# A change to a kernel

A Trainium2 kernel in raw Bass. Each change is traced through the code before it is run; then its result is given, and at the end why.

## The inputs

From the reference program:

~~~python
kernel_name = 'mk_xattn_ffn_d2_seqx_r4_fa2ed1'
~~~

The reference program's inputs, by name, type and shape:

~~~text
x: float32 [4, 1024, 256]
ctx_768: float32 [4, 77, 192]
mask_BxS2_bk0: bool [4, 77]
mask_BxS2_bf1: bool [4, 77]
L0_xattn_ln_x_g: float32 [192]
L0_xattn_ln_x_b: float32 [192]
L0_xattn_ln_l_g: float32 [256]
L0_xattn_ln_l_b: float32 [256]
L0_xattn_qn_g: float32 [64]
L0_xattn_kn_g: float32 [64]
L0_xattn_Wq: float32 [256, 256]
L0_xattn_Wkv: float32 [512, 192]
L0_xattn_Wlkv: float32 [512, 256]
L0_xattn_Wo: float32 [256, 256]
L0_xattn_bo: float32 [256]
L0_ffn_router_w: float32 [8, 256]
L0_ffn_w1: float32 [8, 1024, 256]
L0_ffn_b1: float32 [8, 1024]
L0_ffn_w2: float32 [8, 256, 1024]
L0_ffn_b2: float32 [8, 256]
L1_xattn_Wq: float32 [256, 256]
L1_xattn_Wk: float32 [192, 256]
L1_xattn_Wv: float32 [192, 256]
L1_xattn_Wo: float32 [256, 256]
L1_ffn_gate_w: float32 [256, 8]
L1_ffn_w1: float32 [8, 256, 512]
L1_ffn_w2: float32 [8, 256, 512]
L1_ffn_w3: float32 [8, 512, 256]
~~~

## The kernel

This version passes the check below. Parts that the changes do not touch are left out, as marked.

~~~python
from contextlib import ExitStack
import concourse.bass as bass
from concourse import mybir
F32 = mybir.dt.float32
F16 = mybir.dt.float16
I32 = mybir.dt.int32
U32 = mybir.dt.uint32
U8 = mybir.dt.uint8
ALU = mybir.AluOpType
ACT = mybir.ActivationFunctionType
AX = mybir.AxisListType
P = 128
B = 4
S = 1024
T = B * S // P
TB = S // P
D = 256
# ... lines 18 to 27 left out
E = 8
F0, F1 = 1024, 512
WS = 64.0
class Names:
    pass
class Mem:
    def __init__(self, nc, stack):
        self.nc, self.stack, self.own = nc, stack, []
    def sb(self, name, shape, dt=F32):
        return self.stack.enter_context(self.nc.sbuf_tensor(name, shape, dt))
    def ps(self, name, shape, dt=F32):
        return self.stack.enter_context(self.nc.psum_tensor(name, shape, dt))
    def sem(self, name):
        handle = self.nc.alloc_semaphore(name=name)
        self.own.append(handle)
        return handle
# ... lines 44 to 61 left out
    g.expert = mem.sb("expert", [1, NT], I32)
    g.slot_token = mem.sb("slot_token", [P, BLOCKS], U32)
    g.slot_weight = mem.sb("slot_weight", [P, BLOCKS])
# ... lines 65 to 74 left out
def attention0_inputs(nc, g, a):
    with ExitStack() as st:
# ... lines 77 to 100 left out
        own = m.sb("own", [P, 8])
# ... lines 102 to 110 left out
        hi_done, kt_done, kt_ev = m.sem("c_hi"), m.sem("c_ktd"), m.sem("c_ktev")
# ... lines 112 to 116 left out
        def _(sp):
# ... lines 118 to 131 left out
        def _(act):
# ... lines 133 to 151 left out
            act.activation(lnT[:, 0], tr[:, 2, 0:B * M].rearrange("p (b m) -> p b m", b=B), ACT.Identity,
                           bias=bx[:, 0:1], scale=gx[:, 0:1]).then_inc(ev, 1)
# ... lines 154 to 173 left out
        def _(pool):
# ... lines 175 to 198 left out
        def _(dve):
# ... lines 200 to 262 left out
        def _(pe):
# ... lines 264 to 308 left out
def summarise(dve, g, run, t0, t1, twice):
    seen = 7 * (run - 1)
    tmp, ve = g.stat_tmp[:, :, t0:t1], g.stat_ve[:, t0:t1]
    stats, steps = g.stats[:, t0:t1, :], g.stat_steps
# ... lines 313 to 326 left out
def attention0(nc, g, a):
# ... lines 328 to 331 left out
    EACH = TB * B // E
    with ExitStack() as st:
# ... lines 334 to 341 left out
        hl = m.sb("hl0", [P, 2, 2, 2 * H0, HD0], F16)
# ... lines 343 to 350 left out
        raw = m.sb("w_raw0", [P, 2, PIECE])
        split = m.sb("w_split0", [P, 2, 2, PIECE], F16)
# ... lines 353 to 362 left out
        py = hi[:, 1, :].rearrange("p (c d) -> p c d", c=2)
# ... lines 364 to 367 left out
        hi_done, lo_done, t3_done, e3_done = m.sem("l_hi"), m.sem("l_lo"), m.sem("l_t3"), m.sem("l_e3")
# ... lines 369 to 372 left out
        w_ld, w_kept = ([m.sem(f"a_{n}{i}") for i in range(2)] for n in ("w_ld", "w_kept"))
        w_hi, w_lo = m.sem("a_w_hi"), m.sem("a_w_lo")
# ... lines 375 to 378 left out
        def _(sp):
# ... lines 380 to 388 left out
            def fetch(j):
                src, first = g.pieces[0][j % EACH]
                fetched = src(j // EACH)
                sp.dma_start(raw[:, j % 2:j % 2 + 1, :].rearrange("p o (k n) -> p (o k) n", k=fetched.shape[1]), fetched
                             ).then_inc(w_ld[j % 2], 16)
# ... lines 394 to 427 left out
        def _(pe):
# ... lines 429 to 462 left out
            def scores(b, n):
                u, k = divmod(n, KT)
                half, pair = divmod(u, 2)
# ... lines 466 to 512 left out
            def body(b, more):
                first = b * TB
                pipeline([(lambda l: turn_z(first, l), 0, 2), (lambda l: project(first, l), 1, 2),
                          (lambda l: turn_parts(first, l), 4, 0), (lambda l: l >= TB - 2 and scores(b, l - TB + 2), 3, 0)])
                for n in range(STEPS):
                    if n % 2 == 0:
                        if n:
                            scores(b, n + 1)
                        if n + 2 < STEPS:
                            scores(b, n + 2)
                    values(b, n)
                    u, k = divmod(n, KT)
                    if u > 0 and k == 1:
                        denominators(b, u - 1)
                    if u == 2 and k == 6:
                        output(b, 0)
                if more:
                    turn_z(first + TB, 0)
                denominators(b, UNITS - 1)
                if more:
                    turn_z(first + TB, 1)
                    pe.wait_ge(o_done, UNITS * b + UNITS - 1)
                    project(first + TB, 0)
                output(b, 1)
                if more:
                    project(first + TB, 1)
                pe.wait_ge(x_done, UNITS * b + UNITS)
# ... lines 540 to 545 left out
        def _(act):
            def gain_and_shift(first, l):
# ... lines 548 to 551 left out
                for k in range(2):
                    last = act.activation(lnT[:, i, k, :], zT[:, k, :], ACT.Identity, bias=bl[:, k:k + 1],
                                          scale=gl[:, k:k + 1])
# ... lines 555 to 562 left out
            def high(first, l):
                t, i = first + l, l % 2
                act.wait_ge(n_done, t + 1)
                if l >= 2:
                    act.wait_ge(t3_done, t - 1)
                act.copy(hl[:, i, 0], qk[:, i]).then_inc(hi_done, 1)
# ... lines 569 to 572 left out
            def weight_high(b, q):
                act.wait_ge(w_ld[q % 2], 16 * (TB // 2) * b + 16 * (q // 2) + 16)
                act.wait_ge(w_kept[q % 2], 16 * (TB // 2) * b + 16 * (q // 2) + 16)
                act.mul(split[:, q % 2, 0, :], raw[:, q % 2, :], WS).then_inc(w_hi, 1)
            def exponentials(b, n):
# ... lines 578 to 588 left out
                bias = g.shift[:, B:B + 1] if k < TB else cshift[:]
                act.activation(pr[0:r, n % 4], sc[0:r, n % 2], ACT.Exp, bias=bias).then_inc(e_done, 1)
# ... lines 591 to 595 left out
            def body(b, more):
                first = b * TB
                pipeline([(lambda l: high(first, l), 3, 0), (lambda l: gain_and_shift(first, l), 0, 2),
                          (lambda l: squares(first, l), 1, 2), (lambda l: parts_out(first, l), 4, 0),
                          (lambda l: l % 2 and weight_high(b, l // 2), 1, 0),
                          (lambda l: l >= TB - 2 and exponentials(b, l - TB + 2), 4, 0)])
                for n in range(2, STEPS):
                    exponentials(b, n)
                if more:
                    head(first + TB)
# ... lines 606 to 621 left out
        def _(pool):
# ... lines 623 to 628 left out
            with pool.Fori(0, B) as b:
                pool.wait_ge(mm_done, b * TB + 1)
                pool.tensor_copy(cshift[:], g.shift[0:M, bass.ds(b, 1)]).then_inc(vc_done, 1)
                pool.tensor_copy(kT[:, :, :, S:S + M], g.kctx[:, :, bass.ds(2 * b, 2), 0:M]).then_inc(vc_done, 1)
                pool.tensor_copy(v[0:M, TB, :], g.vctx[:, bass.ds(b, 1), :].rearrange("p o d -> p (o d)")).then_inc(vc_done, 1)
# ... lines 634 to 638 left out
        def _(dve):
            def center(first, l):
# ... lines 641 to 643 left out
                dve.tensor_scalar(z[:, i:i + 1, :], g.x[:, bass.ds(t, 1), :], g.mean[:, bass.ds(t, 1)],
                                  g.rstd[:, bass.ds(t, 1)], ALU.subtract, ALU.mult).then_inc(z_done, 1)
# ... lines 646 to 652 left out
            def norm(first, l):
                t, i = first + l, l % 2
                dve.wait_ge(rn_done, t + 1)
                if l >= 2:
                    dve.wait_ge(hi_done, t - 1)
# ... lines 658 to 664 left out
            def low(first, l):
                t, i = first + l, l % 2
                dve.wait_ge(hi_done, t + 1)
                dve.tensor_tensor(hl[:, i, 1], qk[:, i], hl[:, i, 0], ALU.subtract).then_inc(lo_done, 1)
            def normalise(b, u):
                half, pair = divmod(u, 2)
# ... lines 671 to 686 left out
            def weight_low(b, q):
                dve.wait_ge(w_hi, TB * b + q + 1)
                dve.scalar_tensor_tensor(split[:, q % 2, 1, :], raw[:, q % 2, :], WS, split[:, q % 2, 0, :],
                                         ALU.mult, ALU.subtract).then_inc(w_lo, 1)
            def body(b, more):
                first = b * TB
                pipeline([(lambda l: center(first, l), -1, 2), (lambda l: low(first, l), 3, 0),
                          (lambda l: norm(first, l), 2, 0), (lambda l: sums(first, l), 1, 0), (lambda l: l % 2 and weight_low(b, l // 2), 1, 0)])
                if not more:
                    dve.wait_ge(st_done, LAST)
                    summarise(dve, g, 2, 0, LAST, False)
                for n in range(STEPS):
                    u, k = divmod(n, KT)
                    sum_up(dve, b, n)
                    if u > 0 and k == 2:
                        normalise(b, u - 1)
                    if k == 6:
                        weight_low(b, 4 + u)
                    if u == 2 and k == 7:
                        residual(b, 0)
                if more:
                    center(first + TB, 0)
                    center(first + TB, 1)
                normalise(b, UNITS - 1)
                residual(b, 1)
            center(0, 0)
            center(0, 1)
            batches(dve, body)
            dve.wait_ge(st_done, T)
def hold(eng, g, sem, value):
    eng.wait_ge(sem, value)
    eng.wait_ge(g.consts, 4)
C = 2
BLOCKS = (2 * B * S + E * (P - 1)) // P
PAIRS = (2 * B * S // P - E) // C
# ... lines 722 to 727 stand in the diff
def bring_home(eng, g, layer, e):
    if e > 0:
        eng.wait_ge(g.w_home[layer], 32 * e)
    first = 0
    for home in g.homes:
        n = home.shape[3]
        eng.dma_start(home[:, :, e, :], g.parts[layer][:, :, e, first:first + n]).then_inc(g.w_home[layer], 16)
        first += n
def route(nc, g, layer):
# ... lines 737 to 740 left out
    with ExitStack() as st:
        m = Mem(nc, st)
        nm = g.name
        z = m.sb(nm("z"), [P, R, D])
        parts = g.x[:].bitcast(F16)
# ... lines 746 to 748 left out
        zTs = m.sb(nm("zTs"), [P, 2, 2, P])
# ... lines 750 to 752 left out
        tiles = m.sb(nm("tiles"), [P, NT, E])
        after, ecol, odd_col = m.sb(nm("after"), [P, NT, E]), m.sb(nm("ecol"), [P, NT]), m.sb(nm("odd_col"), [P, NT])
        lanes = m.sb(nm("lanes"), [P, P])
        blocks = m.sb(nm("blocks"), [P, BLOCKS])
# ... lines 757 to 762 left out
        slot, lane, place, block_of, low8, token, share = (m.sb(nm(f"s{i}"), [P, 2, T]) for i in range(7))
# ... lines 764 to 768 left out
        pz = [m.ps(nm(f"pz{i}"), [P, 4, P]) for i in range(2)]
# ... lines 770 to 773 left out
        z_done, hi_done, lo_done = m.sem(nm("z_")), m.sem(nm("hi")), m.sem(nm("lo"))
# ... lines 775 to 784 left out
        def _(sp):
            def store(b):
                sp.wait_ge(lo_done, TB * (b + 1))
                sp.dma_start(g.zrows[b * S:(b + 1) * S, :].rearrange("(t p) d -> p t d", p=P),
                             parts[:, b * TB:(b + 1) * TB, :]).then_inc(stored, 16)
# ... lines 790 to 797 left out
        def _(pool):
# ... lines 799 to 810 left out
        def _(pe):
# ... lines 812 to 846 left out
        def _(act):
            def copy_out(t):
# ... lines 849 to 851 left out
                act.copy(zTs[:, t % 2], pz[t % 2][:, 0:2, :]).then_inc(ev, 1)
            def token_high(t):
                if t % TB == 0:
                    act.wait_ge(g.x_home, 16 * (B * layer + t // TB + 1))
                act.copy(parts[:, t, 0:D], z[:, t % R, :]).then_inc(hi_done, 1)
# ... lines 857 to 869 left out
            for n in range(0, SETS, 2):
                if n:
                    act.wait_ge(lane_act, n // 2)
                for w in range(WAYS):
                    c = n * WAYS + w
                    last = act.activation(apart[:, w, :], lanes[:], ACT.Abs,
                                          bias=lane[:].rearrange("p k t -> p (k t)")[:, c:c + 1])
# ... lines 877 to 880 left out
                act.activation(lane_hot[0][:], apart[:], ACT.Relu, bias=g.ones[:, 0:1], scale=-1.0).then_inc(lane_act, 1)
# ... lines 882 to 886 left out
        def _(dve):
            def center(t):
                if t >= R:
                    dve.wait_ge(t_done, t - R + 1)
                dve.tensor_scalar(z[:, t % R, :], g.x[:, t, :], g.mean[:, t:t + 1], g.rstd[:, t:t + 1],
                                  ALU.subtract, ALU.mult).then_inc(z_done, 1)
            def token_low(t):
                dve.wait_ge(hi_done, t + 1)
                dve.tensor_tensor(parts[:, t, D:2 * D], z[:, t % R, :], parts[:, t, 0:D], ALU.subtract
                                  ).then_inc(lo_done, 1)
# ... lines 897 to 901 left out
            def choose(b):
# ... lines 903 to 921 left out
                dve.tensor_tensor(sm[:, ts], m1[:, ts], m0[:, ts], ALU.subtract).then_inc(shifted, 1)
# ... lines 923 to 933 left out
            for t in range(T):
                token_low(t)
                if t + R < T:
                    dve.wait_ge(lo_done, t + 1)
# ... lines 938 to 986 left out
            def same_block(n):
# ... lines 988 to 991 left out
                if n % 2:
                    dve.tensor_tensor(lane_hot[1][:], per_lane(lanes, P), per_column(place, n, P), ALU.is_equal
                                      ).then_inc(lane_dve, 1)
            same_block(0)
            for i in range(SETS):
                hot = block_hot[i % 2]
                dve.wait_ge(same_done, i + 1)
                dve.tensor_tensor(hot[:, :, 1, :], hot[:, :, 0, :], per_column(share, i, BLOCKS), ALU.mult
# ... lines 1000 to 1006 left out
            step(dve.tensor_tensor(after[:], tiles[:], over_t(odd_end[:], NT), ALU.is_ge))
            step(dve.tensor_reduce(odd_col[:], after[:], AX.X, ALU.add))
            step(dve.tensor_scalar(odd_col[:], odd_col[:], float(E - 1), None, ALU.min))
            step(dve.tensor_tensor(tiles[:], tiles[:], over_t(pair_end[:], NT), ALU.is_ge))
            step(dve.tensor_reduce(ecol[:], tiles[:], AX.X, ALU.add))
            step(dve.scalar_tensor_tensor(ecol[:], ecol[:], float(E), ecol[:], ALU.is_lt, ALU.mult))
            step(dve.tensor_tensor(ecol[:], ecol[:], odd_col[:], ALU.add))
            step(dve.tensor_copy(g.expert[:], ecol[0:1, :]))
            dve.wait_ge(inv_done, COLS)
            step(dve.tensor_tensor(g.slot_token[:], pinv[:, 0:BLOCKS], spare[:, 0:BLOCKS], ALU.add))
            step(dve.tensor_copy(g.slot_weight[:], pinv[:, BLOCKS:2 * BLOCKS]))
# ... lines 1018 to 1028 stand in the diff
        zt = m.sb(nm("zt"), [P, 2, C, 2 * D], F16)
        zTs = m.sb(nm("zTt"), [P, 2, 4, C * P], F16)
        h32 = m.sb(nm("h32"), [P, 2, C * C * P])
        gt = m.sb(nm("g32"), [P, 2, C * C * P]) if layer else None
        hh = m.sb(nm("hh"), [P, 2, NF, C * P], F16)
        hl = m.sb(nm("hl"), [P, 2, NF, C * P], F16)
        ysb = m.sb(nm("ysb"), [P, 2, C, D])
        if layer == 0:
# ... lines 1037 to 1050 stand in the diff
            w_hi, w_lo = m.sem("x_w_hi"), m.sem("x_w_lo")
        g_done = m.sem_if(layer == 1, nm("gd"))
        up_done, act_done = m.sem(nm("up")), m.sem(nm("act"))
        hi_done, lo_done, dn_done, yev = m.sem(nm("hid")), m.sem(nm("lod")), m.sem(nm("dn")), m.sem(nm("yev"))
# ... lines 1055 to 1111 stand in the diff
                gather(i)
            for i in range(NT):
                if i + 3 < NT:
# ... lines 1115 to 1174 stand in the diff
            e = {i: expert_of(pe, i) for i in range(2)}
            turn(0)
            turn(1)
            up(0, e[0])
            for i in range(NT):
                if i + 1 < NT:
# ... lines 1181 to 1335 stand in the diff
    LAG = 4
    SLOT = 4
    C = 4
    SUMMARY = TB + LAG + 3
    with ExitStack() as st:
        m = Mem(nc, st)
        z = m.sb("z1", [P, 2, D])
        zT = m.sb("zT1", [P, 2, P])
        qT = m.sb("qT1", [P, 2, P])
# ... lines 1345 to 1356 left out
        psc = m.ps("psc1", [P, C, 512])
        pt = m.ps("pt1", [M, 2, 4, P])
        front = m.ps("front1", [P, 4, P])
        back = m.ps("back1", [P, 512])
        z_done, t_done, zT_ev, q_done, q_ev = (m.sem("b_" + n) for n in ("z", "t", "zTev", "q", "qev"))
        s_done, add_done, max_done, sub_done, e_done = (m.sem("b_" + n) for n in ("s", "add", "max", "sub", "e"))
        sum_done, r_done, n_done = (m.sem("b_" + n) for n in ("sum", "r", "n"))
# ... lines 1364 to 1367 left out
        ld = [m.sem(f"b_ld{i}") for i in range(2)]
# ... lines 1369 to 1371 left out
        def steps(eng, body):
            head = LAG + 1
            for c in range(-3, head):
                body(0, 0, c, lambda x: 0 <= x)
            with eng.Fori(0, B - 2) as n:
                for r in range(TB):
                    body(n * TB, n, head + r, lambda x: True)
            for c in range(head, 2 * TB + LAG + 2):
                body((B - 2) * TB, B - 2, c, lambda x: x < 2 * TB)
        @block.sync
        def _(sp):
            src = g.rows[0][0:B * S, :].rearrange("(t p) d -> p t d", p=P)
            for r in range(2):
                sp.dma_start(g.x[:, r:r + 1, :], src[:, r:r + 1, :]).then_inc(ld[r], 16)
            with sp.Fori(1, T // 2) as n:
                for r in range(2):
                    sp.wait_ge(ld[r], 16 * n)
                    sp.dma_start(g.x[:, bass.ds(2 * n + r, 1), :], src[:, bass.ds(2 * n + r, 1), :]).then_inc(ld[r], 16)
            for r in range(2):
                sp.wait_ge(ld[r], 16 * (T // 2))
# ... lines 1392 to 1397 left out
        def _(pe):
# ... lines 1399 to 1402 left out
            def body(base, b0, c, live):
# ... lines 1404 to 1468 left out
        def _(act):
            act.dma_start(at.wq[:], a["Wq1"].rearrange("(k p) n -> p k n", p=P)).then_inc(ld_q, 16)
            act.dma_start(at.k[:], g.second[0]).then_inc(ld_k, 16)
            act.dma_start(at.bias[:], g.second[2]).then_inc(ld_k, 16)
            act.dma_start(at.v[:], g.second[1]).then_inc(ld_v, 16)
            act.dma_start(at.wo[:], a["Wo1"].rearrange("(k p) n -> p k n", p=P)).then_inc(ld_o, 16)
            def body(base, b0, c, live):
                if live(c) and c % TB == 0:
                    if c > 0:
                        act.wait_ge(s_done, base + c)
                    else:
                        act.wait_ge(ld_k, 32)
                    act.copy(keys[:].rearrange("p (n h) o m -> p n h o m", n=1),
                             at.k[:, bass.ds(b0 + c // TB, 1)]).then_inc(k_done, 1)
                if live(c):
                    t = base + c
                    act.wait_ge(t_done, t + 1)
                    act.copy(zT[:], front[:, 0:2, :]).then_inc(zT_ev, 1)
                d = c - LAG
                if live(d):
                    t = base + d
                    for n in range(4):
                        act.wait_ge(pt_done, 4 * t + n + 1)
                        act.copy(pT[:, d % 2, 4 * n:4 * n + 4, :], pt[:, n % 2]).then_inc(pt_ev, 1)
                if live(c):
                    t = base + c
                    act.wait_ge(q_done, t + 1)
                    act.copy(qT[:], front[:, 2:4, :]).then_inc(q_ev, 1)
                if live(d):
                    act.wait_ge(o_done, base + d + 1)
                    act.copy(oT[:].rearrange("p n t -> p (n t)"), back[:, 0:2 * P]).then_inc(o_ev, 1)
                if live(d + 1) and (d + 1) % TB == 0:
                    if d + 1 == 0:
                        act.wait_ge(ld_v, 16)
                    act.copy(v[:].rearrange("p (o h) d -> p o h d", o=1), at.v[:, bass.ds(b0 + (d + 1) // TB, 1)]
                             ).then_inc(v_done, 1)
                if live(c - 2):
                    i, t = (c - 2) % SLOT, base + c - 2
                    act.wait_ge(sub_done, t + 1)
                    act.activation(s[:, i], s[:, i], ACT.Exp).then_inc(e_done, 1)
# ... lines 1509 to 1512 left out
        def _(pool):
            def body(base, b0, c, live):
                if c == SUMMARY:
                    roots(pool, g, 4, 0, LAST)
                if live(c + 1):
                    i = (c + 1) % R
                    pool.wait_ge(ve_done, base + c + 2)
                    pool.tensor_tensor(rstd[:, i:i + 1], ve[:, i:i + 1], g.neghalf[:, 0:1], ALU.pow).then_inc(root_done, 1)
                d = c - LAG
                if live(c - 3):
                    i = (c - 3) % SLOT
                    pool.wait_ge(r_done, base + c - 2)
                    pool.tensor_tensor(s[:, i], s[:, i], per_key(rs[:, i, :]), ALU.mult).then_inc(n_done, 1)
                if live(c - 1):
                    i = (c - 1) % SLOT
                    pool.wait_ge(max_done, base + c)
                    pool.tensor_tensor(s[:, i], s[:, i], per_key(mx[:, i, :]), ALU.subtract).then_inc(sub_done, 1)
            steps(pool, body)
        @block.vector
        def _(dve):
            def center(base, c):
# ... lines 1534 to 1538 left out
                dve.tensor_scalar(z[:, c % 2:c % 2 + 1, :], g.x[:, bass.ds(t, 1), :], mv[:, i, 0:1],
                                  rstd[:, i:i + 1], ALU.subtract, ALU.mult).then_inc(z_done, 1)
# ... lines 1541 to 1547 left out
            def tile_stats(base, b0, c):
                t = base + c
                dve.wait_ge(ld[c % 2], 16 * (TB // 2) * b0 + 16 * (c // 2) + 16)
                dve.wait_ge(g.consts, 4)
                dve.bn_stats(stats[:, c % R, :], g.x[:, bass.ds(t, 1), :]).then_inc(seen, 1)
            def body(base, b0, c, live):
# ... lines 1554 to 1568 left out
                if live(d):
# ... lines 1570 to 1574 left out
                    dve.bn_stats(g.stats[:, bass.ds(t, 1), :], xt).then_inc(st_done, 1)
# ... lines 1576 to 1621 left out
def program(nc, a, out):
# ... lines 1623 to 1627 left out
    g.rows = [nc.dram_tensor("token_rows", [B * S + SPARE, D], F32, kind="Internal").ap(), out]
    g.spare = [r[B * S:B * S + SPARE, :] for r in g.rows]
    g.parts = [nc.dram_tensor(f"weight_parts{i}", [P, 2, E, n], F16, kind="Internal").ap()
# ... lines 1631 to 1635 left out
    g.pieces = [[(rows_of(a["w1T"], 0, 1), 0), (rows_of(a["w1T"], 1, 1), PIECE),
                 (rows_of(a["w2T"], 0, 4), 2 * PIECE), (rows_of(a["w2T"], 4, 4), 3 * PIECE)],
                [(rows_of(a["u1"], 0, 2), 0), (rows_of(a["u2"], 0, 2), PIECE), (rows_of(a["u3"], 0, 4), 2 * PIECE)]]
    with ExitStack() as whole:
        mem = Mem(nc, whole)
        setup(nc, mem, g)
        with ExitStack() as st:
# ... lines 1643 to 1646 left out
            g.kctx = m.sb("kctx", [P, 2, 2 * B, MP], F16)
# ... lines 1648 to 1651 left out
            g.bl = m.sb("bl", [P, 2])
            g.bo = m.sb("bo_row", [P, D])
            g.wo = m.sb("wo0", [P, 2, D])
            attention0_inputs(nc, g, a)
            attention0(nc, g, a)
        wA = mem.sb("weights_a", [P, 2, E, 2 * F0], F16)
        def block_of(w, part, e, offset, n):
            return w[:, part, bass.ds(e, 1), offset:offset + n].rearrange("p o n -> p (o n)")
        with ExitStack() as st:
# ... lines 1661 to 1667 stand in the diff
            m = Mem(nc, st)
            at = Names()
            at.k = m.sb("kbd", [P, B, 2, 2, M])
            at.v = m.sb("vpad", [M, B, H1, 32])
            at.bias = m.sb("bias1", [P, B, M])
            at.wq = m.sb("wq1", [P, 2, D])
            at.wo = m.sb("wo1", [P, 2, D])
            attention1(nc, g, a, at)
        g.phase = "e1_"
        with ExitStack() as st:
# ... lines 1678 to 1684 stand in the diff
    import concourse.bacc as bacc
    from concourse.bass_utils import run_bass_kernel_spmd
    nc = bacc.Bacc("TRN2", target_bir_lowering=False, num_devices=1)
    arrays = {f"in_{name}": array for name, array in host_arrays(inputs).items()}
    views = {name[3:]: nc.dram_tensor(name, array.shape, mybir.dt.from_np(array.dtype), kind="ExternalInput").ap()
             for name, array in arrays.items()}
    out = nc.dram_tensor("out_dram", (B * S + SPARE, D), F32, kind="ExternalOutput").ap()
    program(nc, views, out)
    return run_bass_kernel_spmd(nc, [arrays], core_ids=[0]).results[0]["out_dram"][:B * S].reshape(B, S, D)
~~~

## The check

Each version is built for the chip and then run in the instruction-level simulator with its race detector on. The run must end, and the outputs must be finite and agree with the reference within bounds. A version can fail by a data race, a semaphore race, a deadlock, NaN or inf, wrong values, a read of memory that it has not written, or a refusal by the build. The simulator fills memory that was never written with NaN and refuses most reads of bytes that still belong to an earlier tile.

## Change 1, to the kernel above

~~~diff
--- before.py
+++ after.py
@@ -722,6 +722,7 @@
 NT = PAIRS + BLOCKS - C * PAIRS
 PIECE = 1024
 SPARE = C * P
+SINGLES_FROM = 2 * PAIRS - NT
 AHEAD = 5
 AFTER = 2
 LAST = (B - 1) * TB
@@ -1018,11 +1019,27 @@
 def experts(nc, g, a, layer):
     F = F0 if layer == 0 else F1
     NF = F // P
-    UB = 2
-    HB = UB if layer == 0 else 1
     KINDS = 3
-    SPLIT = 1 + KINDS * E // 2
+    PIECES = KINDS * E
+    FIRST_PIECE = 2
     WATCHED = 8
+    single = [i > SINGLES_FROM and (i - SINGLES_FROM) % 2 == 1 for i in range(NT)]
+    cols = [1 if one else C for one in single]
+    per = [4 if one else 2 for one in single]
+    alone = [sum(single[:i]) for i in range(NT)]
+    column = [C * PAIRS + alone[i] if single[i] else C * (i - alone[i]) for i in range(NT)]
+    blocks = [sum(cols[:i]) for i in range(NT + 1)]
+    landed = [16 * sum(cols[i % 2:i + 1:2]) for i in range(NT)]
+    def bank_of(i, q):
+        return 2 * q if layer and single[i] else q
+    def read_out(i, q):
+        return blocks[i] + q % cols[i] + 1 if layer else 2 * blocks[i] + q + 1
+    def bank_free(i, q):
+        return next((read_out(j, p) for j in reversed(range(i)) for p in range(2 * cols[j]) if bank_of(j, p) == bank_of(i, q)), 0)
+    def out_of(i, c):
+        return 1 if single[i] else c
+    def out_free(i, c):
+        return next((blocks[j] + d + 1 for j in reversed(range(i)) for d in range(cols[j]) if out_of(j, d) == out_of(i, c)), 0)
     with ExitStack() as st:
         m = Mem(nc, st)
         nm = g.name
@@ -1037,14 +1054,16 @@
             b1 = m.sb(nm("b1"), [P, E, NF])
             b2 = m.sb(nm("b2"), [P, E, D])
         pz = [m.ps(nm(f"pzt{i}"), [P, 4, C * P], F16) for i in range(2)]
-        ph = m.ps(nm("ph"), [P, C * UB, C * C * P])
+        ph = m.ps(nm("ph"), [P, 4, C * C * P])
         py = [m.ps(nm(f"pyt{i}"), [P, 2, D]) for i in range(C)]
         ld = [m.sem(nm(f"zld{i}")) for i in range(2)]
         sto = [m.sem(nm(f"yst{i}")) for i in range(2)]
         t_done, zev = m.sem(nm("tt")), m.sem(nm("zev"))
         ybias = m.sem_if(layer == 0, nm("yb"))
+        flat = g.x[:].rearrange("p t d -> p (t d)")
+        own_w = flat[:, 4 * PIECE:8 * PIECE].bitcast(F16).rearrange("p (s o n) -> p s o n", s=2, o=2)
+        own_ld = [m.sem(nm(f"own_w{i}")) for i in range(2)]
         if layer == 0:
-            flat = g.x[:].rearrange("p t d -> p (t d)")
             raw = flat[:, 0:2 * PIECE].rearrange("p (s n) -> p s n", s=2)
             split = flat[:, 2 * PIECE:4 * PIECE].bitcast(F16).rearrange("p (s o n) -> p s o n", s=2, o=2)
             w_ld, w_kept = ([m.sem(f"x_{n}{i}") for i in range(2)] for n in ("w_ld", "w_kept"))
@@ -1055,57 +1074,68 @@
         recycle(nc, g, m)
         block = st.enter_context(nc.Block())
         up_w, down_w = g.up_w, g.down_w
-        def extent(i):
-            if i < PAIRS:
-                return C * i, C, 2
-            return i + PAIRS, 1, 4
-        def place(x, per):
-            return x.rearrange("p (f t) -> p f t", f=per)
-        def landed(i):
-            return 16 * C * (i // 2) if i < PAIRS else 16 * (i // 2 + PAIRS // 2)
         def expert_of(eng, i):
-            return eng.value_load(g.expert[0:1, bass.ds(i, 1)], min_val=0, max_val=E - 1)
+            n = PAIRS + alone[i] if single[i] else i - alone[i]
+            return eng.value_load(g.expert[0:1, n:n + 1], min_val=0, max_val=E - 1)
+        def units(i):
+            return range(2 * cols[i]) if layer == 0 else range(cols[i])
+        def hidden(x, q):
+            return x[:, q % 2]
+        def parted(x, i):
+            return x.rearrange("p (f t) -> p f t", f=per[i])
+        def finished(i):
+            return blocks[i - 1] if i >= 1 else 0
         @block.sync
         def _(sp):
+            def fetch_own(i):
+                k = alone[i]
+                if k >= 2:
+                    sp.wait_ge(up_done, 2 * blocks[i - 3])
+                e = expert_of(sp, i)
+                sp.dma_start(own_w[:, k % 2], g.parts[layer][:, :, bass.ds(e, 1), 0:2 * F0].rearrange("p w o n -> p w (o n)")
+                             ).then_inc(own_ld[k % 2], 16)
+            def fetch(j):
+                fetched = g.pieces[1][j % KINDS][0](j // KINDS)
+                sp.dma_start(raw[:, j % 2:j % 2 + 1, :].rearrange("p o (k n) -> p (o k) n", k=fetched.shape[1]), fetched
+                             ).then_inc(w_ld[j % 2], 16)
             if layer == 0:
                 sp.dma_start(b1[:], a["b1"]).then_inc(w_kept[0], 16)
                 sp.dma_start(b2[:], a["b2"].partition_broadcast(P)).then_inc(w_kept[1], 16)
             for e in range(AHEAD, E):
                 bring_home(sp, g, layer, e)
             if layer == 0:
-                def fetch(j):
-                    fetched = g.pieces[1][j % KINDS][0](j // KINDS)
-                    sp.dma_start(raw[:, j % 2:j % 2 + 1, :].rearrange("p o (k n) -> p (o k) n", k=fetched.shape[1]), fetched
-                                 ).then_inc(w_ld[j % 2], 16)
                 fetch(0)
                 fetch(1)
-                for j in range(KINDS * E):
+            for i in range(NT):
+                j = i - FIRST_PIECE
+                if layer == 0 and 0 <= j < PIECES:
                     first = g.pieces[1][j % KINDS][1]
                     sp.wait_ge(w_lo, j + 1)
                     sp.dma_start(g.parts[1][:, :, j // KINDS, first:first + PIECE], split[:, j % 2]
                                  ).then_inc(w_kept[j % 2], 16)
-                    if j + 2 < KINDS * E:
+                    if j + 2 < PIECES:
                         fetch(j + 2)
+                if i + 4 < NT and single[i + 4]:
+                    fetch_own(i + 4)
+            if layer == 0:
                 for i in range(2):
-                    sp.wait_ge(w_kept[i], 16 * (KINDS * E // 2 + 1))
+                    sp.wait_ge(w_kept[i], 16 * (PIECES // 2 + 1))
             sp.wait_ge(g.w_home[layer], 32 * E)
         @block.gpsimd
         def _(pool):
             def gather(i):
                 if i >= 2:
                     pool.wait_ge(t_done, i - 1)
-                b, cols, _ = extent(i)
-                for c in range(cols):
-                    at = bass.IndirectOffsetOnAxis(ap=g.slot_token[:, b + c:b + c + 1], axis=0)
+                for c in range(cols[i]):
+                    at = bass.IndirectOffsetOnAxis(ap=g.slot_token[:, column[i] + c:column[i] + c + 1], axis=0)
                     pool.indirect_dma_start(zt[:, i % 2, c, :], None, g.zrows, at).then_inc(ld[i % 2], 16)
             def add_rows(i):
                 s = i % 2
                 if i > 0:
-                    pool.wait_ge(sto[1 - s], landed(i - 1) + 16 * extent(i - 1)[1])
-                b, cols, _ = extent(i)
-                for c in range(cols):
-                    pool.wait_ge(yev, b + c + 1)
-                    at = bass.IndirectOffsetOnAxis(ap=g.slot_token[:, b + c:b + c + 1], axis=0)
+                    pool.wait_ge(sto[1 - s], landed[i - 1])
+                for c in range(cols[i]):
+                    pool.wait_ge(yev, blocks[i] + c + 1)
+                    at = bass.IndirectOffsetOnAxis(ap=g.slot_token[:, column[i] + c:column[i] + c + 1], axis=0)
                     pool.indirect_dma_start(g.rows[layer], at, ysb[:, s, c, :], None, compute_op=ALU.add
                                             ).then_inc(sto[s], 16)
             for i in range(3):
@@ -1115,60 +1145,54 @@
                     gather(i + 3)
                 add_rows(i)
             for i in (NT - 2, NT - 1):
-                pool.wait_ge(sto[i % 2], landed(i) + 16)
+                pool.wait_ge(sto[i % 2], landed[i])
         @block.tensor
         def _(pe):
             def turn(i):
                 s = i % 2
-                _, cols, _ = extent(i)
-                pe.wait_ge(ld[s], landed(i) + 16 * cols)
+                pe.wait_ge(ld[s], landed[i])
                 if i >= 2:
                     pe.wait_ge(zev, i - 1)
-                for c in range(cols):
+                for c in range(cols[i]):
                     for k in range(4):
                         last = pe.transpose(pz[s][:, k, c * P:(c + 1) * P], zt[:, s, c, k * P:(k + 1) * P], g.ident16[:])
                 last.then_inc(t_done, 1)
+            def weights_up(i, e, wp, k, f):
+                if not single[i]:
+                    return up_w(wp, e, k, f)
+                first = g.up_at(k, f)
+                return own_w[:, alone[i] % 2, wp, first:first + P]
             def up(i, e):
                 s = i % 2
-                b, cols, per = extent(i)
-                single = i >= PAIRS
+                if single[i]:
+                    pe.wait_ge(own_ld[alone[i] % 2], 16 * (alone[i] // 2 + 1))
                 if i < WATCHED:
                     pe.wait_ge(g.w_home[layer], e * 32 + 32)
                 elif i == WATCHED:
                     pe.wait_ge(g.w_home[layer], 32 * E)
                 pe.wait_ge(zev, i + 1)
-                for q in range(UB * cols):
-                    bank = UB * s + q if single else q
-                    if i > 0:
-                        if layer == 0:
-                            pe.wait_ge(act_done, UB * b + q - 3)
-                        elif not single:
-                            pe.wait_ge(act_done if q < UB else g_done, b - C + q % UB + 1)
-                        elif i < PAIRS + 2:
-                            pe.wait_ge(g_done if s else act_done, C * PAIRS)
-                        else:
-                            pe.wait_ge(g_done if q else act_done, b - 1)
-                    out = place(ph[:, bank], per)
-                    for f in range(per):
+                for q in range(2 * cols[i]):
+                    if bank_free(i, q):
+                        pe.wait_ge(act_done if layer == 0 or q < cols[i] else g_done, bank_free(i, q))
+                    out = parted(ph[:, bank_of(i, q)], i)
+                    for f in range(per[i]):
                         n = 0
                         for k in range(2):
                             for wp, zp in ((0, 0), (0, 1), (1, 0)):
-                                last = pe.matmul(out[:, f, :], up_w(wp, e, k, per * q + f), zTs[:, s, 2 * zp + k, 0:cols * P],
-                                                 start=(n == 0), stop=(n == 5))
+                                last = pe.matmul(out[:, f, :], weights_up(i, e, wp, k, per[i] * q + f),
+                                                 zTs[:, s, 2 * zp + k, 0:cols[i] * P], start=(n == 0), stop=(n == 5))
                                 n += 1
                     last.then_inc(up_done, 1)
             def down(i, c, e):
-                s = i % 2
-                b, cols, _ = extent(i)
                 if c == 0:
-                    pe.wait_ge(hi_done, HB * (b + cols))
-                    pe.wait_ge(lo_done, HB * (b + cols))
-                if i > 0:
-                    pe.wait_ge(yev, b + c - 1)
+                    pe.wait_ge(hi_done, len(units(i)) // cols[i] * blocks[i + 1])
+                    pe.wait_ge(lo_done, len(units(i)) // cols[i] * blocks[i + 1])
+                if out_free(i, c):
+                    pe.wait_ge(yev, out_free(i, c))
                 n = 0
                 for f in range(NF):
                     for wp, hp in ((0, hh), (0, hl), (1, hh)):
-                        last = pe.matmul(py[c if i < PAIRS else s][:, 0, :], hp[:, s, f, c * P:(c + 1) * P], down_w(wp, e, f),
+                        last = pe.matmul(py[out_of(i, c)][:, 0, :], hp[:, i % 2, f, c * P:(c + 1) * P], down_w(wp, e, f),
                                          start=(n == 0), stop=(n == 3 * NF - 1))
                         n += 1
                 last.then_inc(dn_done, 1)
@@ -1181,155 +1205,118 @@
                     up(i + 1, e[i + 1])
                 if i + 2 < NT:
                     turn(i + 2)
-                for c in range(extent(i)[1]):
-                    if c == extent(i)[1] - 1 and i + 2 < NT:
-                        e[i + 2] = expert_of(pe, i + 2)
+                for c in range(cols[i]):
+                    if c == 1:
+                        for n in range(i + 2, min(i + 4, NT)):
+                            if n not in e:
+                                e[n] = expert_of(pe, n)
                     down(i, c, e[i])
             if layer == 0:
                 pe.wait_ge(yev, BLOCKS)
                 for _ in range(24):
                     pe.matmul(ph[:, 0], g.ident16[:], zTs[:, 0, 0:2, :].rearrange("p k t -> p (k t)"),
                               start=True, stop=True)
-        def steps(eng, body):
-            body(0, 0, True)
-            body(1, 1, True)
-            for first, last in ((1, SPLIT), (SPLIT, PAIRS // 2)):
-                with eng.Fori(first, last) as n:
-                    body(2 * n, 0, False)
-                    if layer == 0 and first == 1:
-                        weight_high(eng, n, 0)
-                    body(2 * n + 1, 1, False)
-                    if layer == 0 and first == 1:
-                        weight_high(eng, n, 1)
-            for i in range(PAIRS, NT):
-                body(i, i % 2, False, True)
-        def weight_high(act, n, s):
-            act.wait_ge(w_ld[s], 16 * n)
-            hold(act, g, w_kept[s], 16 * n)
-            act.mul(split[:, s, 0, :], raw[:, s, :], WS).then_inc(w_hi, 1)
         @block.scalar
         def _(act):
+            def weight_high(j):
+                act.wait_ge(w_ld[j % 2], 16 * (j // 2 + 1))
+                act.wait_ge(w_kept[j % 2], 16 * (j // 2 + 1))
+                act.mul(split[:, j % 2, 0, :], raw[:, j % 2, :], WS).then_inc(w_hi, 1)
+            def activate(i, q, e):
+                n = len(units(i)) // cols[i] * blocks[i] + q
+                if n >= 2:
+                    act.wait_ge(g_done if layer else lo_done, n - 1)
+                act.wait_ge(up_done, 2 * blocks[i] + q + 1)
+                if layer == 0:
+                    for f in range(per[i]):
+                        last = act.activation(parted(hidden(h32, n), i)[:, f, :], parted(ph[:, bank_of(i, q)], i)[:, f, :],
+                                              ACT.Relu, bias=b1[:, bass.ds(e, 1), per[i] * q + f], scale=1.0 / WS)
+                else:
+                    last = act.activation(hidden(h32, n), ph[:, bank_of(i, q)], ACT.Silu, scale=1.0 / WS)
+                last.then_inc(act_done, 1)
+            def high(i, q):
+                n = len(units(i)) // cols[i] * blocks[i] + q
+                act.wait_ge(g_done if layer else act_done, n + 1)
+                if q == 0 and finished(i):
+                    act.wait_ge(dn_done, finished(i))
+                act.copy(hh[:, i % 2, per[i] * q:per[i] * q + per[i], 0:cols[i] * P],
+                         parted(hidden(gt if layer else h32, n), i)).then_inc(hi_done, 1)
             if layer == 0:
                 act.wait_ge(w_kept[0], 16)
-            def body(i, s, early, single=False):
-                b, cols, per = extent(i) if single else (C * i, C, 2)
-                if layer == 0:
-                    e = expert_of(act, i)
-                def units(q):
-                    slot = s if layer and single else q % 2
-                    bank = UB * s + q if single else q
-                    if not (early and s == 0 and q < 2):
-                        if layer == 0:
-                            act.wait_ge(lo_done, HB * b + q - 1)
-                        else:
-                            act.wait_ge(g_done, HB * b + q - 1)
-                    hold(act, g, up_done, UB * b + q + 1)
-                    if layer == 0:
-                        for f in range(per):
-                            last = act.activation(place(h32[:, slot], per)[:, f, :], place(ph[:, bank], per)[:, f, :],
-                                                  ACT.Relu, bias=b1[:, bass.ds(e, 1), per * q + f], scale=1.0 / WS)
-                    else:
-                        last = act.activation(h32[:, slot], ph[:, bank], ACT.Silu, scale=1.0 / WS)
-                    last.then_inc(act_done, 1)
-                def high(q):
-                    slot = s if layer and single else q % 2
-                    if layer == 0:
-                        act.wait_ge(act_done, HB * b + q + 1)
-                    else:
-                        act.wait_ge(g_done, HB * b + q + 1)
-                    if not early and q == 0:
-                        act.wait_ge(dn_done, extent(i - 1)[0] if single else C * i - C)
-                    src = gt if layer else h32
-                    act.copy(hh[:, s, per * q:per * q + per, 0:cols * P], place(src[:, slot], per)).then_inc(hi_done, 1)
-                units(0)
-                for q in range(1, HB * cols):
-                    units(q)
-                    high(q - 1)
-                high(HB * cols - 1)
-            steps(act, body)
+            for i in range(NT):
+                e = expert_of(act, i) if layer == 0 else None
+                activate(i, 0, e)
+                for q in units(i)[1:]:
+                    activate(i, q, e)
+                    high(i, q - 1)
+                high(i, units(i)[-1])
+                if layer == 0 and 0 <= i - FIRST_PIECE < PIECES:
+                    weight_high(i - FIRST_PIECE)
         @block.vector
         def _(dve):
-            def evacuate(i, s, early, single=False):
-                b, cols, _ = extent(i) if single else (C * i, C, 2)
+            def weight_low(j):
+                dve.wait_ge(w_hi, j + 1)
+                dve.scalar_tensor_tensor(split[:, j % 2, 1, :], raw[:, j % 2, :], WS, split[:, j % 2, 0, :],
+                                         ALU.mult, ALU.subtract).then_inc(w_lo, 1)
+            def evacuate(i):
                 dve.wait_ge(t_done, i + 1)
-                if not early:
-                    dve.wait_ge(up_done, UB * (extent(i - 1)[0] if single else C * i - C))
-                dve.tensor_copy(zTs[:, s, :, 0:cols * P], pz[s][:, :, 0:cols * P]).then_inc(zev, 1)
-            def gated(i, s, early, single=False):
-                b, cols, per = extent(i) if single else (C * i, C, 2)
-                if layer:
-                    for q in range(cols):
-                        slot = s if single else q
-                        bank = UB * s + 1 if single else UB + q
-                        if not (early and s == 0):
-                            dve.wait_ge(lo_done, b + q - 1)
-                        dve.wait_ge(act_done, b + q + 1)
-                        dve.wait_ge(up_done, UB * b + cols + q + 1)
-                        dve.scalar_tensor_tensor(gt[:, slot], ph[:, bank], 1.0 / WS, h32[:, slot], ALU.mult, ALU.mult
-                                                 ).then_inc(g_done, 1)
-            def lows(i, s, early, single=False):
-                b, cols, per = extent(i) if single else (C * i, C, 2)
-                if not early:
-                    dve.wait_ge(dn_done, extent(i - 1)[0] if single else C * i - C)
-                src = gt if layer else h32
-                for q in range(HB * cols):
-                    slot = s if layer and single else q % 2
-                    dve.wait_ge(hi_done, HB * b + q + 1)
-                    dve.tensor_tensor(hl[:, s, per * q:per * q + per, 0:cols * P], place(src[:, slot], per),
-                                      hh[:, s, per * q:per * q + per, 0:cols * P], ALU.subtract).then_inc(lo_done, 1)
-            def hidden_and_next(i, s, following, early, single=False, next_single=False):
-                gated(i, s, early, single)
+                if finished(i):
+                    dve.wait_ge(up_done, 2 * finished(i))
+                dve.tensor_copy(zTs[:, i % 2, :, 0:cols[i] * P], pz[i % 2][:, :, 0:cols[i] * P]).then_inc(zev, 1)
+            def gated(i, q):
+                n = blocks[i] + q
+                if n >= 2:
+                    dve.wait_ge(lo_done, n - 1)
+                dve.wait_ge(act_done, n + 1)
+                dve.wait_ge(up_done, 2 * blocks[i] + cols[i] + q + 1)
+                dve.scalar_tensor_tensor(hidden(gt, n), ph[:, bank_of(i, cols[i] + q)], 1.0 / WS, hidden(h32, n),
+                                         ALU.mult, ALU.mult).then_inc(g_done, 1)
+            def low(i, q):
+                n = len(units(i)) // cols[i] * blocks[i] + q
+                if q == 0 and finished(i):
+                    dve.wait_ge(dn_done, finished(i))
+                dve.wait_ge(hi_done, n + 1)
+                own = (slice(None), i % 2, slice(per[i] * q, per[i] * q + per[i]), slice(0, cols[i] * P))
+                dve.tensor_tensor(hl[own], parted(hidden(gt if layer else h32, n), i), hh[own], ALU.subtract
+                                  ).then_inc(lo_done, 1)
+            def result(i):
                 if layer == 0:
-                    lows(i, s, early, single)
-                if following:
-                    evacuate(i + 1, 1 - s, False, next_single)
-                if layer:
-                    lows(i, s, early, single)
-            def result(i, s, half, early, single=False):
-                b, cols, _ = extent(i) if single else (C * i, C, 2)
-                if layer == 0:
-                    if early:
+                    if i == 0:
                         dve.wait_ge(w_kept[1], 16)
                     e = expert_of(dve, i)
-                if not early:
-                    dve.wait_ge(sto[s], landed(i) if single else 16 * C * half)
-                for c in range(cols):
-                    share = g.slot_weight[:, bass.ds(b + c, 1)]
-                    y = py[s if single else c]
+                if i >= 2:
+                    dve.wait_ge(sto[i % 2], landed[i - 2])
+                for c in range(cols[i]):
+                    share = g.slot_weight[:, column[i] + c:column[i] + c + 1]
+                    y = py[out_of(i, c)]
+                    dve.wait_ge(dn_done, blocks[i] + c + 1)
                     if layer == 0:
-                        hold(dve, g, dn_done, b + c + 1)
-                        dve.scalar_tensor_tensor(ysb[:, s, c:c + 1, :], y[:, 0:1, :], 1.0 / WS,
+                        dve.scalar_tensor_tensor(ysb[:, i % 2, c:c + 1, :], y[:, 0:1, :], 1.0 / WS,
                                                  b2[:, bass.ds(e, 1), :], ALU.mult, ALU.add).then_inc(ybias, 1)
-                        dve.wait_ge(ybias, b + c + 1)
-                        dve.tensor_scalar(ysb[:, s, c, :], ysb[:, s, c, :], share, None, ALU.mult
+                        dve.wait_ge(ybias, blocks[i] + c + 1)
+                        dve.tensor_scalar(ysb[:, i % 2, c, :], ysb[:, i % 2, c, :], share, None, ALU.mult
                                           ).then_inc(yev, 1)
                     else:
-                        dve.wait_ge(dn_done, b + c + 1)
-                        dve.tensor_scalar(ysb[:, s, c, :], y[:, 0, :], share, 1.0 / WS,
+                        dve.tensor_scalar(ysb[:, i % 2, c, :], y[:, 0, :], share, 1.0 / WS,
                                           ALU.mult, ALU.mult).then_inc(yev, 1)
-            evacuate(0, 0, True)
-            evacuate(1, 1, True)
-            gated(0, 0, True)
-            lows(0, 0, True)
-            hidden_and_next(1, 1, True, True)
-            result(0, 0, 0, True)
-            hidden_and_next(2, 0, True, False)
-            result(1, 1, 0, True)
-            def weight_low(n, s):
-                dve.wait_ge(w_hi, 2 * n + s - 1)
-                dve.scalar_tensor_tensor(split[:, s, 1, :], raw[:, s, :], WS, split[:, s, 0, :],
-                                         ALU.mult, ALU.subtract).then_inc(w_lo, 1)
-            with dve.Fori(1, SPLIT) as n:
-                for s in range(2):
-                    i = 2 * n + s
-                    hidden_and_next(i + 1, 1 - s, True, False)
-                    result(i, s, n, False)
-                    if layer == 0:
-                        weight_low(n, s)
-            for i in range(2 * SPLIT, NT):
+            evacuate(0)
+            evacuate(1)
+            for i in range(-1, NT):
                 if i + 1 < NT:
-                    hidden_and_next(i + 1, (i + 1) % 2, i + 2 < NT, False, i + 1 >= PAIRS, i + 2 >= PAIRS)
-                result(i, i % 2, i // 2, False, i >= PAIRS)
+                    if layer:
+                        for q in units(i + 1):
+                            gated(i + 1, q)
+                    else:
+                        for q in units(i + 1)[:-1]:
+                            low(i + 1, q)
+                    if 2 <= i + 2 < NT:
+                        evacuate(i + 2)
+                    for q in units(i + 1) if layer else units(i + 1)[-1:]:
+                        low(i + 1, q)
+                if i >= 0:
+                    result(i)
+                    if layer == 0 and 0 <= i - FIRST_PIECE < PIECES:
+                        weight_low(i - FIRST_PIECE)
             dve.wait_ge(yev, BLOCKS)
 def attention1(nc, g, a, at):
     R = 4
@@ -1661,7 +1648,8 @@
             wB = Mem(nc, st).sb("weights_b", [P, 2, E, (F0 // P) * D], F16)
             g.homes = [wA, wB]
             route(nc, g, 0)
-            g.up_w = lambda part, e, k, f: block_of(wA, part, e, k * F0 + f * P, P)
+            g.up_at = lambda k, f: k * F0 + f * P
+            g.up_w = lambda part, e, k, f: block_of(wA, part, e, g.up_at(k, f), P)
             g.down_w = lambda part, e, f: block_of(wB, part, e, f * D, D)
             experts(nc, g, a, 0)
         with ExitStack() as st:
@@ -1678,7 +1666,8 @@
             w3 = Mem(nc, st).sb("weights_3", [P, 2, E, (F1 // P) * D], F16)
             g.homes = [wA, w3]
             route(nc, g, 1)
-            g.up_w = lambda part, e, k, f: block_of(wA, part, e, f // 4 * PIECE + k * F1 + f % 4 * P, P)
+            g.up_at = lambda k, f: f // 4 * PIECE + k * F1 + f % 4 * P
+            g.up_w = lambda part, e, k, f: block_of(wA, part, e, g.up_at(k, f), P)
             g.down_w = lambda part, e, f: block_of(w3, part, e, f * D, D)
             experts(nc, g, a, 1)
 def kernel(**inputs):
~~~

### Trace

1. Hunks in order.
 - Constants: `SINGLES_FROM`.
 - `experts` head: `single`, `cols`, `per`, `alone`, `column`, `blocks`, `landed`, and the helpers for banks of `ph` and tiles of `py`.
 - Allocations: `ph` becomes `[P, 4, 512]`; `own_w` is a view of the second half of `g.x`; semaphores `own_ld`.
 - SP: `fetch_own`, and the piece loop is merged into the tile loop. Pool: columns and `sto`/`ld` counts.
 - PE: bank waits, `own_w` weights, expert loads. ACT and DVE: loops unrolled, slots by global unit number, `hold` dropped.
 - `program`: `g.up_at` is split out of `g.up_w`.

2. Sizes. BLOCKS = 9208//128 = 71, PAIRS = 28, NT = 43, SINGLES_FROM = 13. Singles are i = 14, 16, ..., 42, which is 15; pairs are 0..13 and 15, 17, ..., 41, which is 28. `blocks[43]` = 56 + 15 = 71, equal to the final `yev` wait. Columns for singles run 56..70 and for pairs 0..55. The expert index is 28 + `alone` for singles, 0..27 for pairs, so every entry is used once.

3. PSUM space: `pz` is 2 banks (4*256*2 bytes each), `ph` 4, `py` 2. Eight banks, the same as before.

4. Does `own_w` fit, and is it free? `flat` has 8192 fp32; the range 4096:8192 bitcast gives 8192 fp16 = 2*2*2048. The source `0:2*F0` is 2048 per part. `raw` and `split` occupy 0:4096, disjoint. In `route` the same bytes hold `parts`, which `store(b)` copies to `zrows`. The wait on `stored` lies in left-out lines, but the pool gathers `zrows` without its own wait, in a later block. The printed `experts` lines read nothing else from that half, and `attention1` loads `g.x` anew.

5. Does the offset in `own_w` match? Layer 0: `k * F0 + f * P`, at most 1920 + 128 = 2048. Layer 1: `f // 4 * PIECE + k * F1 + f % 4 * P`, at most 1024+512+384+128 = 2048. Both equal the offset in the home copy. `g.parts[1]` is complete: layer 0 ends with `w_kept` >= 16*13 on both slots, which is 12 stores plus one bias load each.

6. Is `own_w` overwritten early? Single k uses slot k%2; its predecessor there is tile i-4. `sp.wait_ge(up_done, 2 * blocks[i - 3])` counts all of `up(i-4)`. For i=18, k=2: blocks[15] = 29, so 58 increments, reached after `up(14)`. `up_done` rises by 2*cols per tile in both layers. PE waits `own_ld` >= 16*(k//2+1); fetch k+2 starts only after `up` of k, so no two fetches in flight share a semaphore. The Trainium skill's DMA page warns of exactly that sharing, and it does not arise.

7. Can SP be too late? `fetch_own(14)` stands in SP trip 10, after `w_lo` >= 9, given by `weight_low(8)` after `result(10)`. PE wants it in `up(14)` at its trip 13. In general trip i-4 needs `result(i-4)`, which needs `down(i-4)`, well before `up(i)`. No cycle.

8. Piece pipeline. `weight_high(j)` waits `w_ld` 16*(j//2+1) and `w_kept` of the same count. j=0 is met by the `b1` load; j=2 needs 32, so store 0 has landed and `split[0]` is free. `fetch(j+2)` follows `w_lo` >= j+1, which implies both reads of `raw[j%2]` are done. The last piece, 23, runs at i=25. Closed.

9. PE expert loads: a pair tile fills i+2 and i+3 at c==1. i=0 gives 2, 3; i=13 gives 16; i=15 gives 18; single trips load nothing. `up(17)` at i=16 uses the value loaded at i=14? No, at 14 nothing is loaded. Correction: tile 17 was loaded at i=15 as i+2, along with 18. `e[42]` comes at i=39. No missing key.

10. Bank waits, layer 0. `read_out(j,p)` = 2*blocks[j]+p+1 equals the `act_done` count after `activate(j,p)`. Pair 15 after single 14: banks 0, 1 wait for tile 14 (57, 58), banks 2, 3 for tile 13 (55, 56). Layer 1: ACT reads banks 0, 1, DVE banks 2, 3; a single uses 0 and 2. q=1 of a single is not below cols=1, so it takes `g_done`, the engine that last read bank 2. Good in both orders.

11. `py`: a single writes `py[1]`. `out_free(14,0)` = 28, the `yev` of pair 13's c=1. `out_free(15,0)` = 27 and `out_free(15,1)` = 29. Each is the last DVE read of that bank.

12. Slots. Layer 0 unit n writes `h32[n%2]` after `lo_done` >= n-1, so `low` of unit n-2 is done, and that waited for `hi_done`. Layer 1: `h32` by `g_done` >= n-1, `gt` by `lo_done` >= n-1. A lone unit of a single flips parity, but all users index by the same n. `hh`/`hl` wait `dn_done` >= blocks[i-1], all downs through i-2. `zTs` waits `up_done` 2*blocks[i-1]; a zero is skipped only for i <= 1.

13. Deadlock around `evacuate(t+1)`, which in layer 0 sits between the lows of tile t. It needs `turn(t+1)`, behind `up(t)`. `up(t)` needs activations of t-1; layer 0 `activate(t-1,3)` needs `low(t-1,1)`, earlier on DVE. For single t the units are 0, 1 and `activate(t,0)` needs `low` only up to tile t-1. Layer 1 `up(t)` q=2 needs `gated(t-1)`, also past. `gather(t+1)` follows `add_rows(t-3)`, whose `yev` came two DVE trips ago. Startup: `evacuate(2)` needs `up(0)` and `turn(2)`; `up(1)` needs four activations, the fourth needing lows 0 and 1, issued before. No cycle.

14. Pool: `landed[i-1]` for `sto[1-s]`, so row adds of successive tiles stay serial. Columns of a pair belong to one expert, so tokens differ; the spare indices are computed in left-out lines, but pair columns keep their old grouping. `ysb` reuse waits `landed[i-2]`. Final values 16*42 and 16*29 agree with the increments.

15. Shapes and dropped `hold`. `parted` gives [P,2,256] or [P,4,128], matching `hh[..., 0:cols*P]`. `hold` added a wait for `g.consts`, which earlier blocks already needed; the counts are now constants. The same-engine chain through `ysb` still waits `ybias`. `value_load` on SP is new; the Trainium skill does not say anything against it, and it reads `g.expert`, written in the previous block.

16. Weighing: no fault followed to an end. The riskiest new access is the DMA into `own_w` over the second half of `g.x`, closed by `sp.wait_ge(up_done, 2 * blocks[i - 3])` for reuse and by the end of the `route` block for the first fill, which rests partly on left-out lines. The forecast is that the version will pass.

Verdict before the run: it passes the check (chance of passing: 86 in 100).

### Result

The version passed the check. It also gave the right result on a Trainium2 chip.

## Why change 1 passed

A near version deadlocked:

~~~text
DeadlockException: Deadlock detected!
simulate(): machine quiescent with 6 timeline(s) still parked — deadlock:
  Core 0: DVE waits for ACT, ACT waits for PE, PE waits for SP, SP waits for DVE.
  The program has branches, so an instruction said to be still to come may never run.
  Core 0: DVE is stuck at I-22063 (TensorTensor, kernel.py:1280): e0_hid (Sem150) is 56 and must be >= 57. ACT I-19336 (TensorCopy, kernel.py:1242) would add 1, but comes 18 instructions after I-42180, where ACT is stuck; 85 more instructions would add to it.
[cut]
~~~

From that version to this one:

~~~diff
--- before.py
+++ after.py
@@ -1116,6 +1116,6 @@
                     if j + 2 < PIECES:
                         fetch(j + 2)
-                if single[i]:
-                    fetch_own(i)
+                if i + 4 < NT and single[i + 4]:
+                    fetch_own(i + 4)
             if layer == 0:
                 for i in range(2):
~~~

The easiest thing to break is when SP issues the weight copy for a lone block. SP runs in order, and in layer 0 trip `i` first executes `sp.wait_ge(w_lo, j + 1)` with `j = i - 2`. DVE raises `w_lo` only in `weight_low(j)`, after `result(i)`.

`if i + 4 < NT and single[i + 4]: fetch_own(i + 4)` issues tile 14's copy in trip 10, after `w_lo` >= 9. `weight_low(8)` supplies that after `result(10)`, and none of this needs tile 14.

The near version called `fetch_own(i)` in trip 14, behind `w_lo` waits for 12 and then 13. DVE runs `low(14, 0)` before `result(13)` and `weight_low(11)`, so `w_lo` stays at 11. The message shows DVE held there: `e0_hid` is 56 and must be 57, which is 2 * 28 + 1, the first unit of tile 14. ACT lacks `up(14)`, PE lacks `own_ld`, and SP lacks `w_lo`. SP is likely parked on 12 in trip 13, since its value is not printed.

The rule comes from the code's queue order, and the message confirms the cycle. The version shown also gave the right result on a chip.

The trace in hindsight. The forecast was right. Step 7 decided it: it places `fetch_own(14)` in SP trip 10 behind `w_lo` >= 9, and `up(14)` in PE trip 13, which is the exact dependence that closed into a cycle in the near version. Step 9 has one incomplete phrase, "i=15 gives 18": that tile loads 17 and 18, as the step itself then says. The other counts hold on recounting, among them 43 tiles, 71 blocks, the bank waits 55 to 58 and the final 16*42 and 16*29. Steps 4 and 14 rested on left-out lines, for the `stored` wait and the spare indices. The result bears both out for this input. The closing step named the DMA into `own_w` as the riskiest access, weighed its reuse and its first fill, and passed over issue time.

To carry over. When a load is moved into an in-order queue that also waits for another engine's progress, find every such wait ahead of the load and check that each can be met without any work that consumes the load.
